# A change to a kernel

A Trainium2 kernel in raw Bass. Each change is traced through the code before it is run; then its result is given, and at the end why.

## The inputs

The reference program's inputs, by name, type and shape:

~~~text
L0_attn_x: float32 [8, 1024, 256]
L0_attn_W_attn: float32 [768, 256]
L0_attn_b_attn: float32 [768]
L0_attn_W_proj: float32 [256, 256]
L0_attn_b_proj: float32 [256]
L0_attn_rel_emb: float32 [32, 16]
L0_ffn_in_proj_w: float32 [768, 256]
L0_ffn_in_proj_b: float32 [768]
L0_ffn_out_proj_w: float32 [256, 256]
L0_ffn_out_proj_b: float32 [256]
L0_ffn_ln1_g: float32 [256]
L0_ffn_ln1_b: float32 [256]
L0_ffn_ln2_g: float32 [256]
L0_ffn_ln2_b: float32 [256]
L0_ffn_wg: float32 [256, 8]
L0_ffn_w1: float32 [8, 256, 1024]
L0_ffn_b1: float32 [8, 1024]
L0_ffn_w2: float32 [8, 1024, 256]
L0_ffn_b2: float32 [8, 256]
~~~

## The kernel

This version passes the check below. Parts that the changes do not touch are left out, as marked.

~~~python
from contextlib import ExitStack
import numpy as np
import concourse.bass as bass
from concourse import mybir
F32 = mybir.dt.float32
BF16 = mybir.dt.bfloat16
I32 = mybir.dt.int32
U32 = mybir.dt.uint32
ALU = mybir.AluOpType
ACT = mybir.ActivationFunctionType
AX = mybir.AxisListType
P = 128
B, T, C = 8, 1024, 256
S = B * T
KB = C // P
TILES = S // P
GT = 4
GW = GT * P
# ... lines 19 to 22 left out
NE = 8
FF = 1024
CAP = S // NE
AH = 16
AD = C // AH
HG = 4
# ... lines 29 to 39 left out
class Core:
    def __init__(self, nc, ctx):
        self.nc, self.ctx = nc, ctx
        self.ps = ctx.enter_context(nc.psum_tensor("banks", [P, 8, 512], F32))
        self.indirect = [ctx.enter_context(nc.semaphore(f"indirect{i}")) for i in range(16)]
    def keep(self, name, shape, dt=F32):
        return self.ctx.enter_context(self.nc.sbuf_tensor(name, shape, dt))
class Phase(ExitStack):
    def __init__(self, core, name):
        super().__init__()
        self.core, self.name, self.sems = core, name, []
    def sb(self, name, shape, dt=F32):
        return self.enter_context(self.core.nc.sbuf_tensor(f"{self.name}_{name}", shape, dt))
    def sem(self, name):
        sem = self.enter_context(self.core.nc.semaphore(f"{self.name}_{name}"))
        self.sems.append(sem)
        return sem
# ... lines 57 to 59 left out
    def _clear(self):
        for sem in self.sems:
            self.core.nc.gpsimd.sem_clear(sem)
        self.core.nc.all_engine_barrier()
def wait_apart(eng, sem, value):
    eng.wait_ge(sem, value)
    if not isinstance(value, int):
        eng.nop(nofuse=True)
def row_bcast(ap_1d, n):
    return bass.AP(tensor=ap_1d.tensor, offset=ap_1d.offset, ap=[[0, P], [1, n]])
# ... lines 70 to 74 left out
            body(it * 2 + u, u)
    for g in range(count - hi, count):
        body(g, g % 2)
def under(g, k):
# ... lines 79 to 85 stand in the diff
    core.identb = core.keep("identb", [P, P], BF16)
    core.mask = core.keep("mask", [P, 4 * P], BF16)
    core.before = core.keep("before", [P, P])
    core.ones = core.keep("ones", [P, P])
    core.winT = core.keep("winT", [P, KB, 3 * C])
    core.woutT = core.keep("woutT", [P, KB, C])
    core.wattnT = core.keep("wattnT", [P, KB, 3 * C])
    core.wprojT = core.keep("wprojT", [P, KB, C])
    core.wg = core.keep("wg", [P, KB, NE])
    core.rows = {k: core.keep("row_" + k, [P, C]) for k in
                 ("ffn_v", "ffn_out", "ln1_g", "ln1_b", "ln2_g", "ln2_b", "attn_v", "proj")}
    core.ffn_qk_b = core.keep("ffn_qk_b", [P, 4])
    core.attn_qk_b = core.keep("attn_qk_b", [P, 4])
# ... lines 99 to 104 stand in the diff
    with Phase(core, "const") as ph:
# ... lines 106 to 120 stand in the diff
        line = ph.sb("line", [AH, 2, 3 * P])
        zero = ph.sb("zero", [AH, P])
        col = ph.sb("col", [P, P], I32)
        coli = ph.sb("coli", [P, P], I32)
        colf = ph.sb("colf", [P, P])
        s_w, s_emb, s_rows, s_line, s_near, s_neard, s_flip = (
            ph.sem(x) for x in ("w", "emb", "rows", "line", "near", "neard", "flip"))
        s_pool, s_dve, s_ident, s_tps, s_tsb, s_linesb = (
            ph.sem(x) for x in ("pool", "dve", "ident", "tps", "tsb", "linesb"))
        jobs = []
        for m in range(6):
            jobs.append((m, core.winT, m * P))
        for m in range(2):
            jobs.append((6 + m, core.woutT, m * P))
        for m in range(6):
            jobs.append((8 + m, core.wattnT, m * P))
        for m in range(2):
            jobs.append((14 + m, core.wprojT, m * P))
        block = ph.block()
        @block.sync
        def _(sp):
            for k, (name, at, n) in enumerate((("L0_ffn_in_proj_w", 0, 6), ("L0_ffn_out_proj_w", 6, 2),
                                               ("L0_attn_W_attn", 8, 6), ("L0_attn_W_proj", 14, 2))):
                sp.dma_start(wraw[:, at:at + n, :], d[name].rearrange("(m p) c -> p m c", p=P)).then_inc(s_w, 16)
            with nc.allow_non_contiguous_dma("small transposed loads"):
                sp.dma_start(embT[:, :], d["L0_attn_rel_emb"].rearrange("b h -> h b")).then_inc(s_emb, 16)
                sp.dma_start(core.ffn_qk_b[:, :], d["L0_ffn_in_proj_b"][0:2 * C].rearrange("(j p) -> p j", p=P)).then_inc(s_emb, 16)
                sp.dma_start(core.attn_qk_b[:, :], d["L0_attn_b_attn"][0:2 * C].rearrange("(j p) -> p j", p=P)).then_inc(s_emb, 16)
            sp.dma_start(b1raw[:, :], d["L0_ffn_b1"].rearrange("e (k p) -> (e k) p", p=P)).then_inc(s_b1, 16)
            sp.wait_ge(s_linesb, 2)
            sp.dma_start(relrow, line[:, :, :]).then_inc(s_line, 16)
            sp.wait_ge(s_line, 16)
            for way in range(2):
                for at in range(0, AH, AH // 4):
# ... lines 155 to 171 stand in the diff
            nc.gpsimd.memset(core.ones[:, :], 1.0).then_inc(s_pool, 1)
            pool.wait_ge(s_pool, 2)
            nc.gpsimd.affine_select(out=core.ident[:, :], in_=core.ident[:, :], compare_op=ALU.not_equal, fill=1.0,
                                    base=0, pattern=[[-1, P]], channel_multiplier=1).then_inc(s_ident, 1)
            nc.gpsimd.affine_select(out=core.before[:, :], in_=core.ones[:, :], compare_op=ALU.is_gt, fill=0.0,
                                    base=0, pattern=[[1, P]], channel_multiplier=-1).then_inc(s_pool, 1)
            nc.gpsimd.iota(col[:, :], pattern=[[1, P]], base=P, channel_multiplier=-1).then_inc(s_ident, 1)
            nc.gpsimd.memset(flip[:, :], 0.0).then_inc(s_pool, 1)
            pool.wait_ge(s_pool, 4)
            nc.gpsimd.affine_select(out=flip[:, :], in_=flip[:, :], compare_op=ALU.not_equal, fill=1.0,
                                    base=1 - P, pattern=[[1, P]], channel_multiplier=1).then_inc(s_flip, 1)
            nc.gpsimd.memset(core.mhalf[:, :], -0.5).then_inc(s_pool, 1)
        @block.vector
        def _(dve):
# ... lines 186 to 191 left out
            dve.wait_ge(s_emb, 48)
            link(nc.vector.tensor_scalar(rel[:, :], embT[:, :], -1.0, embT[:, NBUCKET - 1:NBUCKET], ALU.mult, ALU.add))
            for j, (b, lo) in enumerate(order):
                hi = order[j + 1][1] if j + 1 < len(order) else 2 * P
                w, at = hi - lo, 2 * P - hi
                while w:
                    step = min(w, P)
                    nc.vector.tensor_scalar(line[:, 0, at:at + step], zero[:, 0:step], rel[:, b:b + 1], None, ALU.add)
                    at, w = at + step, w - step
                w, at = hi - lo + (hi == 2 * P), P - 1 + lo
                while w:
                    step = min(w, P)
                    nc.vector.tensor_scalar(line[:, 1, at:at + step], zero[:, 0:step], rel[:, b:b + 1], None, ALU.add)
                    at, w = at + step, w - step
            nc.vector.memset(line[:, 1, 0:P - 1], BIG).then_inc(s_linesb, 1)
            nc.vector.memset(line[:, 0, 2 * P:3 * P], BIG).then_inc(s_linesb, 1)
# ... lines 208 to 210 left out
            link(nc.vector.tensor_copy(colf[:, :], coli[:, :]))
            for h in range(FH):
                link(nc.vector.tensor_scalar(core.mask[:, h * P:(h + 1) * P], colf[:, :], 1.0, -BIG, ALU.min, ALU.mult))
            dve.wait_ge(s_rows, 16 * 9)
# ... lines 215 to 235 stand in the diff
            for dst, src, n in (("ffn_v", d["L0_ffn_in_proj_b"][2 * C:3 * C], C), ("ffn_out", d["L0_ffn_out_proj_b"], C),
                                ("ln1_g", d["L0_ffn_ln1_g"], C), ("ln1_b", d["L0_ffn_ln1_b"], C),
# ... lines 238 to 255 stand in the diff
            pe.wait_ge(s_w, 64)
            for i, (slot, _, _) in enumerate(jobs):
                if i >= 4:
                    pe.wait_ge(s_tsb, i - 3)
                for k in range(KB):
                    mm = nc.tensor.transpose(core.ps[:, i % 4, k * P:(k + 1) * P], wraw[:, slot, k * P:(k + 1) * P],
                                             core.ident[:, :])
# ... lines 263 to 281 stand in the diff
    rowsg = rows.rearrange("(p t) c -> p t c", p=P)
    with Phase(core, name) as ph:
        xin = ph.sb("xin", [P, 2, GT, C])
# ... lines 285 to 304 left out
        s_load = [ph.sem("load0"), ph.sem("load1")]
        s_store = [ph.sem("store0"), ph.sem("store1")]
        s_ahead = [ph.sem("ahead0"), ph.sem("ahead1")]
        s_xb = ph.sem("xb")
        (s_xst, s_xmv, s_xve, s_xrs, s_xn, s_xres, s_xTps, s_xTsb, s_qkps, s_qsb, s_ksb, s_vps, s_vsb,
         s_sps, s_negm, s_exp, s_rinv, s_pn, s_pTps, s_pTsb, s_ops, s_osb, s_yps, s_res, s_yst, s_ymv, s_yve, s_yrs,
         s_yn, s_ymul, s_y1, s_gx, s_lgps, s_lgT, s_lgtr, s_lgsb, s_kz, s_seed) = (ph.sem(x) for x in (
# ... lines 312 to 314 left out
        s_back, s_wback, s_cols, s_gh, s_sums, s_zeros, s_centred, s_gps, s_gate = (ph.sem(x) for x in (
            "back", "wback", "cols", "gh", "sums", "zeros", "centred", "gps", "gate"))
        bank = [core.ps[:, i, :] for i in range(8)]
# ... lines 318 to 323 left out
        def _(sp):
# ... lines 325 to 348 left out
        def _(pe):
# ... lines 350 to 549 left out
        def _(act):
# ... lines 551 to 639 left out
        def _(dve):
# ... lines 641 to 694 left out
            def q_out(n, u, j):
# ... lines 696 to 698 left out
                nc.vector.tensor_scalar(qT[:, u, j, :], bank[QK], core.ffn_qk_b[:, j:j + 1], FD ** -0.5,
                                        ALU.add, ALU.mult).then_inc(s_qsb, 1)
            def v_out(n, u, h):
# ... lines 702 to 704 left out
                nc.vector.tensor_tensor(vv[:, u, 2 * h:2 * h + 2, :], bank[VY].rearrange("p (t c) -> p t c", t=2),
                                        over(core.rows["ffn_v"][:, :], 2, 1), ALU.add).then_inc(s_vsb, 1)
# ... lines 707 to 711 left out
            def logits_out(n):
                dve.wait_ge(s_lgtr, n + 1)
                dve.wait_ge(s_yrs, n + 1)
                for t in range(GT):
                    at = GW // 2 + (t % 2 * 2 + t // 2) * NE
# ... lines 717 to 721 left out
            def gate_weights():
# ... lines 723 to 731 left out
                for i in range(2):
                    for k in range(KB):
                        nc.vector.tensor_scalar(gh[:, k, i * NE:(i + 1) * NE], core.wg[:, k, :], cols[:, 2 * i + k:2 * i + k + 1],
                                                None, ALU.mult).then_inc(s_gh, 1)
# ... lines 736 to 797 left out
        def _(pool):
# ... lines 799 to 806 left out
            def y_scale(n, u):
                pool.wait_ge(s_yn, n + 1)
                nc.gpsimd.tensor_tensor(y1[:, u, :, :], y1[:, u, :, :], over(core.rows["ln1_g"][:, :], GT, 1),
                                        ALU.mult).then_inc(s_ymul, 1)
# ... lines 811 to 849 left out
def tail(core, name, logits, rows, d, w12d, b12d, out, turn):
    nc = core.nc
    FB = FF // P
    CT = TILES // NG * 2
    MINE = (2, 5)
    with Phase(core, name) as ph:
        def tile(n, *shape, dt=F32):
            return ph.sb(n, [P, *shape], dt)
        mx, se, first, keep, loc, rank, drop, dscan, t2, t3 = (tile(n, TILES) for n in (
            "mx", "se", "first", "keep", "loc", "rank", "drop", "dscan", "t2", "t3"))
# ... lines 860 to 862 left out
        def lent(k, *shape):
            n, k = int(np.prod(shape)), int(k * ROWS)
            names = "abc"[:len(shape)]
            return flat[:, k:k + n].rearrange(f"p ({' '.join(names)}) -> p {' '.join(names)}", **dict(zip(names, shape)))
        CHUNKS = TILES // CT
# ... lines 868 to 875 stand in the diff
        ei = tile("ei", NE, dt=I32)
        rowtot = tile("rowtot", NE + 1)
        base = tile("base", NE + 1)
        s_dve, s_iota, s_dif, s_ex, s_rt, s_base, s_drt, s_dbase = (ph.sem(x) for x in (
# ... lines 880 to 883 left out
        s_zero = ph.sem("zero")
# ... lines 885 to 887 left out
        s_ib, s_ni, s_onb, s_ona, s_onm, s_ong, s_invps, s_inv = (ph.sem(x) for x in (
            "ib", "ni", "onb", "ona", "onm", "ong", "invps", "inv"))
        w12 = ph.sb("w12", [P, KB, NE * C])
        b12 = ph.sb("b12", [P, NE * C])
        s_w = ph.sem("w")
        y1 = ph.sb("y1", [P, 2, GT, C])
# ... lines 894 to 901 stand in the diff
        s_got, s_sent = core.indirect[0:2], core.indirect[2]
        got0, sent0 = turn * 16 * TILES // 2, turn * 16 * TILES
        s_tps, s_tsb, s_zps, s_sum, s_st, s_mv, s_ve, s_sd, s_inv2, s_rs, s_norm, s_scaled, s_fin, s_marked, s_seed = (
            ph.sem(x) for x in ("tps", "tsb", "zps", "sum", "st", "mv", "ve", "sd", "inv2", "rs", "norm", "scaled", "fin",
                                "marked", "seed"))
        gnow = ph.sb("gnow", [P, 2, GT])
        s_gnow, s_mine, s_y1 = ph.sem("gnow"), ph.sem("mine"), ph.sem("y1")
        bank = [core.ps[:, i, :] for i in range(8)]
# ... lines 910 to 921 left out
        def _(sp):
            def load_w1(e):
                if e >= 2:
# ... lines 925 to 947 stand in the diff
        @block.gpsimd
        def _(pool):
            nc.gpsimd.iota(ei[:, :], pattern=[[1, NE]], base=0, channel_multiplier=0).then_inc(s_iota, 1)
# ... lines 951 to 953 left out
            def gather(n):
                if n >= 2:
                    got(pool, n - 2, n % 2)
                for t in range(GT):
                    i = n * GT + t
                    pool.indirect_dma_start(xs[:, n, t, :], None, rows,
                                            bass.IndirectOffsetOnAxis(ap=inv[:, i:i + 1], axis=0)
# ... lines 961 to 968 stand in the diff
                for t in range(GT):
                    i = n * GT + t
                    pool.indirect_dma_start(out, bass.IndirectOffsetOnAxis(ap=inv[:, i:i + 1], axis=0),
# ... lines 972 to 974 left out
        def _(act):
            act.wait_ge(s_dif, 1)
            nc.scalar.activation(ex[:, :, :], dif[:, :, :], ACT.Exp).then_inc(s_ex, 1)
            def turned(e):
                for q in range(4):
                    act.wait_ge(s_etps, e * 4 + q + 1)
                    if e >= 2:
                        act.wait_ge(s_w12ps, e - 1)
                    nc.scalar.copy(w1T[e % 2][:, 2 * q:2 * q + 2, :], bank[q].rearrange("p (f c) -> p f c", f=2)
                                   ).then_inc(s_etsb, 1)
            def w12_out(e):
                act.wait_ge(s_w12ps, e + 1)
                nc.scalar.copy(w12[:, :, e * C:(e + 1) * C], bank[4 + e % 2].rearrange("p (k c) -> p k c", k=KB)
                               ).then_inc(s_w12sb, 1)
# ... lines 989 to 999 left out
            def place(n, u):
                got(act, n, u)
                if not under(n, 2):
                    act.wait_ge(s_tps, 2 * n - 2)
                act.nop(nofuse=True)
                nc.scalar.copy(y1[:, u, :, :], all_rows(n, 0, C)).then_inc(s_y1, 1)
            def xT_out(n, u):
                for k in range(KB):
                    act.wait_ge(s_tps, 2 * n + k + 1)
                    if not under(n, 2):
                        act.wait_ge(s_zps, 2 * n - 2)
                    nc.scalar.copy(xT[:, u, k, :], bank[2 * u + k]).then_inc(s_tsb, 1)
            def seeds(n, u):
                for h in range(2):
                    if not under(n, 2):
                        wait_apart(act, s_sum, 2 * n - 3 + h)
                    nc.scalar.copy(bank[4 + 2 * u + h].rearrange("p (t c) -> p t c", t=2),
                                   over(b12[:, expert(n, u)], 2, 1)).then_inc(s_seed, 1)
# ... lines 1018 to 1038 left out
            act.wait_ge(s_w, 32 if turn else 16)
# ... lines 1040 to 1058 left out
        def _(pe):
            def turn_w1(e):
                pe.wait_ge(s_w1[e % 2], e // 2 * 16 + 16)
                for q in range(4):
                    if e:
                        pe.wait_ge(s_etsb, e * 4 - 3 + q)
                    for fb in range(2 * q, 2 * q + 2):
                        for k in range(KB):
                            at = (fb % 2 * KB + k) * P
                            mm = nc.tensor.transpose(bank[q][:, at:at + P], w1[e % 2][:, k, fb * P:(fb + 1) * P],
                                                     core.ident[:, :])
# ... lines 1070 to 1082 stand in the diff
                nc.tensor.matmul(bank[6][:, 0:NE], core.before[:, :], rowtot[:, 0:NE], start=True, stop=True)
                nc.tensor.matmul(bank[6][:, NE:2 * NE], core.ones[:, :], rowtot[:, 0:NE], start=True, stop=True).then_inc(s_base, 1)
            def dropped():
                pe.wait_ge(s_drt, 1)
                nc.tensor.matmul(bank[6][:, 2 * NE:2 * NE + 1], core.before[:, :], rowtot[:, NE:NE + 1], start=True, stop=True
                                 ).then_inc(s_dbase, 1)
            def inverse():
                for q in range(CHUNKS):
# ... lines 1091 to 1093 left out
                    else:
                        pe.wait_ge(s_ong, q + 1 - sum(m < q for m in MINE))
                    for k in range(CT):
                        i = q * CT + k
# ... lines 1098 to 1103 stand in the diff
                dropped()
                turn_w1(1)
                product(0)
                turn_w1(2)
                inverse()
                for e in range(1, NE):
# ... lines 1110 to 1116 stand in the diff
                inverse()
                pe.wait_ge(s_w, 32)
            pe.wait_ge(s_inv, 1)
            for i in range(4):
                mm = nc.tensor.matmul(bank[4 + i], core.ones[:, :], w12[:, 0, 0:2 * C], start=True, stop=True)
                mm.then_inc(s_marked, 1)
            def transposes(n, u):
                pe.wait_ge(s_y1, n + 1)
                if not under(n, 2):
                    pe.wait_ge(s_tsb, 2 * n - 2)
                for k in range(KB):
# ... lines 1128 to 1130 left out
                    mm.then_inc(s_tps, 1)
            def products(n, u):
                pe.wait_ge(s_tsb, 2 * n + 2)
# ... lines 1134 to 1149 left out
        def _(dve):
# ... lines 1151 to 1203 left out
            link(V.scalar_tensor_tensor(out=t3[:, :], in0=first[:, :], scalar=float(CAP), in1=loc[:, :],
                                        op0=ALU.mult, op1=ALU.add))
            link(V.tensor_tensor(t3[:, :], t3[:, :], keep[:, :], ALU.mult))
# ... lines 1207 to 1216 left out
            for q in range(CHUNKS):
                at = slice(q * CT, (q + 1) * CT)
                V.tensor_tensor(ona[:, q, :, TILES:2 * TILES], over(af[:, at], TILES, 2),
                                over(ib_f[:, 0:TILES], CT, 1), ALU.is_equal).then_inc(s_ona, 1)
                V.tensor_tensor(onb[:, q, :, :], over(bf[:, at], P, 2), over(ib_f[:, :], CT, 1),
                                ALU.is_equal).then_inc(s_onb, 1)
                dve.wait_ge(s_ona, q + 1)
                V.tensor_tensor(ona[:, q, :, 0:TILES], ona[:, q, :, TILES:2 * TILES], over(number[:, at], TILES, 2),
                                ALU.mult).then_inc(s_onm, 1)
                if q in MINE:
                    dve.wait_ge(s_onm, q + 1)
                    V.tensor_tensor(ona[:, q, :, TILES:2 * TILES], ona[:, q, :, TILES:2 * TILES], over(gate[:, at], TILES, 2),
                                    ALU.mult).then_inc(s_mine, 1)
# ... lines 1230 to 1235 stand in the diff
                nc.vector.tensor_copy(gnow[:, u, :], gates[:, bass.ds(n * GT, GT)]).then_inc(s_gnow, 1)
                wait_apart(dve, s_gnow, n + 1)
                for h in range(2):
                    if h:
                        wait_apart(dve, s_zps, 2 * n + 2)
                    for t in (2 * h, 2 * h + 1):
                        ins = nc.vector.scalar_tensor_tensor(
                            out=row(n, t, 0, C), in0=bank[4 + 2 * u + h][:, (t % 2) * C:(t % 2 + 1) * C],
                            scalar=gnow[:, u, t:t + 1], in1=row(n, t, 0, C), op0=ALU.mult, op1=ALU.add)
# ... lines 1245 to 1255 left out
            def factors(n, u):
# ... lines 1257 to 1261 left out
                nc.vector.scalar_tensor_tensor(out=nb[:, u, :], in0=mv[:, u, :, 0], scalar=-1.0,
                                               in1=rs[:, u, :], op0=ALU.mult, op1=ALU.mult).then_inc(s_rs, 1)
            def scale(n):
                wait_apart(dve, s_norm, n + 1)
                nc.vector.tensor_tensor(all_rows(n, 0, C), all_rows(n, 0, C), over(core.rows["ln2_g"][:, :], GT, 1),
                                        ALU.mult).then_inc(s_scaled, 1)
# ... lines 1268 to 1279 left out
def attention_qkv(core, x, qd, kd, vall):
    nc = core.nc
    rows = x.rearrange("(g t p) c -> g p t c", p=P, t=GT)
    with Phase(core, "qkv") as ph:
# ... lines 1284 to 1288 left out
        s_load = [ph.sem("load0"), ph.sem("load1")]
        s_store = [ph.sem(f"store{j}") for j in range(4)]
        (s_xst, s_xmv, s_xve, s_xrs, s_xn, s_tps, s_tsb0, s_tsb1, s_qkps, s_f, s_hi, s_r, s_mid, s_lo, s_vps, s_vsb) = (
            ph.sem(x) for x in ("xst", "xmv", "xve", "xrs", "xn", "tps", "tsb0", "tsb1", "qkps", "f", "hi", "r",
                                "mid", "lo", "vps", "vsb"))
        bank = [core.ps[:, i, :] for i in range(8)]
        QK, V = (2, 3, 6, 7), (4, 5)
# ... lines 1296 to 1299 left out
        def _(sp):
            def load(n, u):
                if not under(n, 2):
                    sp.wait_ge(s_tps, 2 * (n - 1))
# ... lines 1304 to 1318 left out
        def _(pe):
            def transposes(n, u):
# ... lines 1321 to 1324 left out
                for k in range(KB):
# ... lines 1326 to 1328 left out
                    mm.then_inc(s_tps, 1)
# ... lines 1330 to 1353 left out
        def _(act):
            def xT_out(n, u):
                act.wait_ge(s_tps, 2 * n + 1)
# ... lines 1357 to 1379 left out
        def _(dve):
# ... lines 1381 to 1397 left out
            def value(n, j):
# ... lines 1399 to 1401 left out
                nc.vector.tensor_scalar(f[:, j, :], bank[QK[j]], core.attn_qk_b[:, j:j + 1],
                                        -(AD ** -0.5) if j < 2 else 1.0, ALU.add, ALU.mult).then_inc(s_f, 1)
# ... lines 1404 to 1406 left out
            def xT_out(n, u):
                dve.wait_ge(s_tps, 2 * n + 2)
# ... lines 1409 to 1441 left out
        def _(pool):
# ... lines 1443 to 1480 left out
def attention_core(core, qd, kd, neard, neardT, lowd, vall):
# ... lines 1482 to 1493 left out
    TILE = [(g, i, *GROUPS[g][i]) for g in range(NGR) for i in range(TILES_OF[g])]
# ... lines 1495 to 1502 left out
    def step_cost(s):
        half, _, ii = step(s)
# ... lines 1505 to 1514 left out
    SEQ = [x for t in range(NT) for x in
           [("step", s, t) for s in STEPS_AT[t]] + [("turn", half, t) for half in range(2) if t == TURN_AT[half]]]
    ROUND = len(SEQ)
    with Phase(core, "attn") as ph:
# ... lines 1519 to 1530 left out
        s_load = [ph.sem(f"load{i}") for i in range(3)]
        s_bT = [ph.sem(f"bT{i}") for i in range(3)]
        s_near = [ph.sem(f"near{hh}") for hh in range(HG)]
        s_part = [ph.sem("part0"), ph.sem("part1")]
        s_lowd = [ph.sem("lowd0"), ph.sem("lowd1")]
        s_row = [ph.sem("row0"), ph.sem("row1")]
        s_fin = [ph.sem("fin0"), ph.sem("fin1")]
        (s_vz, s_one, s_vb, s_bz, s_lz, s_S, s_low, s_lowT, s_chain, s_ST, s_exp, s_PV, s_Osb, s_Y, s_rinv,
         s_marked, s_seed) = (
            ph.sem(x) for x in ("vz", "one", "vb", "bz", "lz", "S", "low", "lowT", "chain", "ST", "exp", "PV", "Osb",
# ... lines 1541 to 1553 left out
        def _(sp):
# ... lines 1555 to 1570 left out
            def near(n):
                for hh in range(HG):
                    if not under(n, 1):
                        sp.wait_ge(s_low, STEPS * (n - 1) + STEPS // 2 + (hh + 1) * HALF)
                    sp.dma_start(bias[:, hh, T - 2 * P:T], neard[bass.ds(n % NHG * HG + hh, 1), :, :].rearrange(
                        "h p k -> p (h k)")).then_inc(s_near[hh], 16)
            def rows(n, u, half):
# ... lines 1578 to 1603 left out
        def _(pe):
            def free(n, k):
                for m, at in [(n, x) for x in range(k - 2, -1, -2)] + [(n - 1, x) for x in range(ROUND - 2 + k % 2, -1, -2)]:
# ... lines 1607 to 1609 left out
                    kind, x, _ = SEQ[at]
# ... lines 1611 to 1626 left out
            def tile(n, u, t):
                _, _, half, near, pieces = TILE[t]
# ... lines 1629 to 1636 left out
                at = 0
# ... lines 1638 to 1644 left out
            def weigh_v(n, u, g):
# ... lines 1646 to 1652 left out
                for i in range(TILES_OF[g]):
                    at = 0
# ... lines 1655 to 1699 left out
        def _(act):
            def seed(n, u, t):
# ... lines 1702 to 1706 left out
                near = biasT[:, u, pieces[0][0], :]
# ... lines 1708 to 1710 left out
                else:
                    nc.scalar.copy(tbank[t % 3][:, 3 * P:4 * P], bias[:, 0, 0:P])
                    nc.scalar.copy(tbank[t % 3][:, 0:3 * P], near).then_inc(s_seed, 1)
            def exps(n, u, t):
                g, i, _, _, pieces = TILE[t]
# ... lines 1716 to 1745 left out
        def _(dve):
            def minimum(n, s, k):
                half, hh, ii = step(s)
                i = half * HALF + ii
                if s < HALF * HG and ii == 0:
                    dve.wait_ge(s_near[hh], 16 * n + 16)
# ... lines 1752 to 1763 left out
            def finish(n, half, k):
# ... lines 1765 to 1768 left out
                nc.vector.tensor_tensor(
# ... lines 1770 to 1772 left out
                    over(rinv[:, half, :, :].rearrange("p i h -> p (i h)"), AD, 2), ALU.mult).then_inc(s_fin[half], 1)
# ... lines 1774 to 1795 left out
        def _(pool):
# ... lines 1797 to 1801 left out
            def parts(n, half):
# ... lines 1803 to 1806 left out
                nc.gpsimd.tensor_copy(lowp[:, half, 0, :], lowT[:, half, :]).then_inc(s_chain, 1)
                wait_apart(pool, s_chain, count + 1)
                nc.gpsimd.tensor_tensor(lowr[:, half, :], lowT[:, half, :], lowp[:, half, 0, :],
                                        ALU.subtract).then_inc(s_chain, 1)
                wait_apart(pool, s_chain, count + 2)
                nc.gpsimd.tensor_copy(lowp[:, half, 1, :], lowr[:, half, :]).then_inc(s_chain, 1)
                wait_apart(pool, s_chain, count + 3)
# ... lines 1814 to 1830 left out
def attention_out(core, x, vall, out):
    nc = core.nc
    rows, outs = (a.rearrange("(g t p) c -> g p t c", p=P, t=GT) for a in (x, out))
    with Phase(core, "proj") as ph:
# ... lines 1835 to 1837 left out
        s_load = [ph.sem("load0"), ph.sem("load1")]
        s_store = [ph.sem("store0"), ph.sem("store1")]
        s_y, s_xb, s_tps, s_tsb0, s_tsb1, s_ops, s_osb = (ph.sem(x) for x in (
            "y", "xb", "tps", "tsb0", "tsb1", "ops", "osb"))
        bank = [core.ps[:, i, :] for i in range(8)]
        block = ph.block()
        @block.sync
        def _(sp):
# ... lines 1846 to 1852 left out
        def _(pool):
            def body(n, u):
                if not under(n, 2):
                    pool.wait_ge(s_tps, 2 * (n - 1))
# ... lines 1857 to 1861 left out
        def _(pe):
            def transposes(n, u):
# ... lines 1864 to 1867 left out
                for k in range(KB):
# ... lines 1869 to 1871 left out
                    mm.then_inc(s_tps, 1)
# ... lines 1873 to 1889 left out
        def _(act):
            def yT_out(n, u):
                act.wait_ge(s_tps, 2 * n + 1)
# ... lines 1893 to 1904 left out
        def _(dve):
            def yT_out(n, u):
                dve.wait_ge(s_tps, 2 * n + 2)
                nc.vector.tensor_copy(yT[:, u, 1, :], bank[2 * u + 1]).then_inc(s_tsb1, 1)
            yT_out(0, 0)
            def body(n, u):
# ... lines 1911 to 1913 left out
                nc.vector.tensor_tensor(xr[:, u, :, :], xr[:, u, :, :], over(core.rows["proj"][:, :], GT, 1),
# ... lines 1915 to 1922 left out
def ffn(core, name, x, rows, d, w12d, b12d, out, turn):
    with Phase(core, name) as ph:
        logits = ph.sb("logits", [P, TILES, NE])
        ffn_attention(core, name + "_a", x, rows, logits, turn == 0)
        tail(core, name + "_t", logits, rows, d, w12d, b12d, out, turn)
def macaron(nc, d, out):
# ... lines 1929 to 1933 left out
    rows = scratch("rows", (S, 2 * C))
    w12d, b12d = scratch("w12d", (P, KB * NE * C)), scratch("b12d", (P, NE * C))
    qd, kd = (scratch(n, (B * C, 3, T), BF16) for n in ("qparts", "kparts"))
    relrow = scratch("relrow", (AH, 2, 3 * P))
    neard = scratch("neard", (AH, P, 2 * P))
    neardT = scratch("neardT", (AH, P, 3 * P))
# ... lines 1940 to 1946 stand in the diff
            attention_qkv(core, x1, qd, kd, vall)
            attention_core(core, qd, kd, neard, neardT, lowd, vall)
            attention_out(core, x1, vall, x2)
        ffn(core, "ffn2", x2, rows, d, w12d, b12d, y, 1)
_INS = ["L0_attn_x", "L0_attn_W_attn", "L0_attn_b_attn", "L0_attn_W_proj", "L0_attn_b_proj", "L0_attn_rel_emb",
        "L0_ffn_in_proj_w", "L0_ffn_in_proj_b", "L0_ffn_out_proj_w", "L0_ffn_out_proj_b", "L0_ffn_ln1_g",
        "L0_ffn_ln1_b", "L0_ffn_ln2_g", "L0_ffn_ln2_b", "L0_ffn_wg", "L0_ffn_w1", "L0_ffn_b1", "L0_ffn_w2",
        "L0_ffn_b2"]
# ... lines 1955 to 1971 left out
~~~

## The check

Each version is built for the chip and then run in the instruction-level simulator with its race detector on. The run must end, and the outputs must be finite and agree with the reference within bounds. A version can fail by a data race, a semaphore race, a deadlock, NaN or inf, wrong values, a read of memory that it has not written, or a refusal by the build. The simulator fills memory that was never written with NaN and refuses most reads of bytes that still belong to an earlier tile. The race detector takes semaphore waits and drains, with what follows from them, as order. Queue order serves between TensorE's matmuls and transposes, except in the row-tile case below; on another engine it does not order a compute instruction's write after an earlier compute instruction's read, whatever the distance. It also counts as data races, when nothing orders them, two engines on one PSUM bank and 32-partition quadrant, reads included; two matmuls from different row tiles of one tiling mode into one bank and quadrant; and two Pool instructions in which different Q7 cores both read or both write the same 16 partitions, the cores being counted from each operand's start partition. A wait on an engine's compute instruction covers its earlier compute instructions. Most reads of SBUF or PSUM bytes last written under another tensor's name are refused, padding included.

## Change 1, to the kernel above

~~~diff
--- before.py
+++ after.py
@@ -79,7 +79,7 @@
     return isinstance(g, int) and g < k
 def over(ap, count, at):
     return ap.unsqueeze(at).to_broadcast(list(ap.shape[:at]) + [count] + list(ap.shape[at:]))
-def prepare(core, d, relrow, neard, neardT, b12d):
+def prepare(core, d, relrow, neard, neardT):
     nc = core.nc
     FB = FF // P
     core.ident = core.keep("ident", [P, P])
@@ -99,6 +99,7 @@
     core.mhalf = core.keep("mhalf", [P, GT])
     core.gatew = core.keep("gatew", [P, 2 * KB, 32])
     core.gate_in, core.gate_row = core.keep("gate_in", [P, 1]), core.keep("gate_row", [P, NE])
+    core.b1T = core.keep("b1T", [P, NE * FB])
     core.fourth = core.keep("fourth", [P, 2 * NE])
     starts = bucket_starts()
     order = [(b, s) for b, s in enumerate(starts) if s is not None]
@@ -106,15 +107,8 @@
         wraw = ph.sb("wraw", [P, 16, C])
         hankel = ph.sb("hankel", [P, 2 * AH, 2 * P])
         toeplitz = hankel
-        w2 = ph.sb("w2", [P, NE, FB, C])
         b1raw = ph.sb("b1raw", [NE * FB, P])
-        b1T = ph.sb("b1T", [P, NE * FB])
-        acc = ph.sb("acc", [P, NE, C])
-        b2r = ph.sb("b2r", [P, NE * C])
-        b12 = ph.sb("b12", [P, NE * C])
-        s_ew = [ph.sem(f"ew{i}") for i in range(NE)]
-        s_b2, s_b1, s_chain, s_acc, s_b12ps, s_b12sb, s_kept, s_b1ps, s_b1sb = (
-            ph.sem(x) for x in ("b2", "b1", "chain", "acc", "b12ps", "b12sb", "kept", "b1ps", "b1sb"))
+        s_b1, s_b1ps, s_b1sb, s_teven, s_todd = (ph.sem(x) for x in ("b1", "b1ps", "b1sb", "teven", "todd"))
         flip = ph.sb("flip", [P, P])
         embT = ph.sb("embT", [AH, NBUCKET])
         rel = ph.sb("rel", [AH, NBUCKET])
@@ -155,17 +149,16 @@
                     src = bass.AP(tensor=relrow.tensor, offset=(at * 2 + way) * 3 * P,
                                   ap=[[1, P], [2 * 3 * P, AH // 4], [1, 2 * P]])
                     sp.dma_start(hankel[:, way * AH + at:way * AH + at + AH // 4, :], src).then_inc(s_near, 16)
-            sp.wait_ge(s_tsb, len(jobs) + AH // 2)
+            sp.wait_ge(s_teven, AH // 4)
+            sp.wait_ge(s_todd, AH // 4)
             sp.dma_start(neard.rearrange("h p k -> p h k"), toeplitz[:, 0:AH, :]).then_inc(s_neard, 16)
-            sp.wait_ge(s_tsb, len(jobs) + AH)
+            sp.wait_ge(s_teven, AH // 2)
+            sp.wait_ge(s_todd, AH // 2)
             for at, w in ((0, 2 * P), (2 * P, P)):
                 sp.dma_start(neardT[:, :, at:at + w].rearrange("h p k -> p h k"), toeplitz[:, AH:2 * AH, 0:w]
                              ).then_inc(s_neard, 16)
-            sp.wait_ge(s_b12sb, NE)
-            sp.dma_start(b12d, b12[:, :]).then_inc(s_kept, 16)
             sp.wait_ge(s_neard, 48)
             sp.wait_ge(s_rows, 16 * 9)
-            sp.wait_ge(s_kept, 16)
         @block.gpsimd
         def _(pool):
             nc.gpsimd.memset(core.ident[:, :], 0.0).then_inc(s_pool, 1)
@@ -215,21 +208,12 @@
             link(nc.vector.tensor_scalar(core.rows["ln2_g"][:, :], core.rows["ln2_g"][:, :], 0.5, None, ALU.mult))
             link(nc.vector.tensor_scalar(core.rows["ln2_b"][:, :], core.rows["ln2_b"][:, :], 0.5, None, ALU.mult))
             dve.wait_ge(s_b1ps, 1)
-            nc.vector.tensor_copy(b1T[:, :], core.ps[:, 7, 0:NE * FB]).then_inc(s_b1sb, 1)
-            dve.wait_ge(s_b1sb, 1)
-            for e in range(NE):
-                dve.wait_ge(s_ew[e], 16)
-                nc.vector.tensor_scalar(acc[:, e, :], w2[:, e, 0, :], b1T[:, e * FB:e * FB + 1], None, ALU.mult).then_inc(s_chain, 1)
-                for fb in range(1, FB):
-                    dve.wait_ge(s_chain, e * (FB - 1) + fb)
-                    nc.vector.scalar_tensor_tensor(out=acc[:, e, :], in0=w2[:, e, fb, :], scalar=b1T[:, e * FB + fb:e * FB + fb + 1],
-                                                   in1=acc[:, e, :], op0=ALU.mult, op1=ALU.add
-                                                   ).then_inc(s_chain if fb < FB - 1 else s_acc, 1)
-            dve.wait_ge(s_b2, 16)
-            for e in range(0, NE, 2):
-                dve.wait_ge(s_b12ps, e + 2)
-                nc.vector.tensor_tensor(b12[:, e * C:(e + 2) * C], core.ps[:, 4 + e // 2 % 2, :], b2r[:, e * C:(e + 2) * C],
-                                        ALU.add).then_inc(s_b12sb, 2)
+            nc.vector.tensor_copy(core.b1T[:, :], core.ps[:, 7, 0:NE * FB]).then_inc(s_b1sb, 1)
+            for i in range(len(jobs) + 1, len(jobs) + AH, 2):
+                dve.wait_ge(s_tps, i + 1)
+                h = 2 * (i - len(jobs))
+                nc.vector.tensor_copy(toeplitz[:, h:h + 2, :], core.ps[:, i % 4, :].rearrange(
+                    "p (h k) -> p h k", h=2)).then_inc(s_todd, 1)
         @block.scalar
         def _(act):
             act.dma_start(core.wg[:, :, :], d["L0_ffn_wg"].rearrange("(k p) e -> p k e", p=P)).then_inc(s_rows, 16)
@@ -238,18 +222,15 @@
                                 ("ln2_g", d["L0_ffn_ln2_g"], C), ("ln2_b", d["L0_ffn_ln2_b"], C),
                                 ("attn_v", d["L0_attn_b_attn"][2 * C:3 * C], C), ("proj", d["L0_attn_b_proj"], C)):
                 act.dma_start(core.rows[dst][:, :], row_bcast(src, n)).then_inc(s_rows, 16)
-            for e in range(NE):
-                act.dma_start(w2[:, e, :, :], d["L0_ffn_w2"][e, :, :].rearrange("(k p) c -> p k c", p=P)).then_inc(s_ew[e], 16)
-            act.dma_start(b2r[:, :], row_bcast(d["L0_ffn_b2"].rearrange("e c -> (e c)"), NE * C)).then_inc(s_b2, 16)
             for i, (_, dst, at) in enumerate(jobs):
                 act.wait_ge(s_tps, i + 1)
                 nc.scalar.copy(dst[:, :, at:at + P],
                                core.ps[:, i % 4, 0:KB * P].rearrange("p (k c) -> p k c", k=KB)).then_inc(s_tsb, 1)
-            for i in range(len(jobs), len(jobs) + AH):
+            for i in range(len(jobs), len(jobs) + AH, 2):
                 act.wait_ge(s_tps, i + 1)
                 h = 2 * (i - len(jobs))
                 nc.scalar.copy(toeplitz[:, h:h + 2, :], core.ps[:, i % 4, :].rearrange("p (h k) -> p h k", h=2)
-                               ).then_inc(s_tsb, 1)
+                               ).then_inc(s_teven, 1)
         @block.tensor
         def _(pe):
             pe.wait_ge(s_ident, 1)
@@ -263,19 +244,16 @@
                 mm.then_inc(s_tps, 1)
             pe.wait_ge(s_b1, 16)
             nc.tensor.transpose(core.ps[:, 7, 0:NE * FB], b1raw[:, :], core.ident[0:NE * FB, 0:NE * FB]).then_inc(s_b1ps, 1)
+            pe.wait_ge(s_tsb, len(jobs))
             pe.wait_ge(s_flip, 1)
-            pe.wait_ge(s_near, 16 * 8)
-            for i in range(len(jobs), len(jobs) + AH):
-                pe.wait_ge(s_tsb, i - 3)
-                h = 2 * (i - len(jobs))
+            for j in range(AH):
+                i, h = len(jobs) + j, 2 * j
+                if j % 2 == 0:
+                    pe.wait_ge(s_near, 16 * (j // 2 + 1))
+                if j >= 4:
+                    pe.wait_ge((s_teven, s_todd)[j % 2], j // 2 - 1)
                 nc.tensor.matmul(core.ps[:, i % 4, :], flip[:, :], hankel[:, h:h + 2, :], start=True,
                                  stop=True).then_inc(s_tps, 1)
-            for e in range(NE):
-                pe.wait_ge(s_acc, e + 1)
-                if e >= 4 and e % 2 == 0:
-                    pe.wait_ge(s_b12sb, e - 2)
-                nc.tensor.matmul(core.ps[:, 4 + e // 2 % 2, e % 2 * C:(e % 2 + 1) * C], core.ones[:, :], acc[:, e, :],
-                                 start=True, stop=True).then_inc(s_b12ps, 1)
 def ffn_attention(core, name, x, rows, logits, first):
     nc = core.nc
     xg = x.rearrange("(p t) c -> p (t c)", p=P)
@@ -868,8 +846,8 @@
         onb, ona = lent(0, CHUNKS, CT, P), lent(4, CHUNKS, CT, 2 * TILES)
         dif, ex, cand = (lent(8 + i / 4, TILES, NE) for i in range(3))
         hot, scan, a3, b3 = (lent(9 + i / 4, NE, TILES) for i in range(4))
-        w1 = [lent(12 + i, KB, FF) for i in range(2)]
-        w2 = [lent(14 + i, FB, C) for i in range(2)]
+        w1 = [lent(10 + i, KB, FF) for i in range(2)]
+        w2 = [lent(12 + i, FB, C) for i in range(4)]
         onest = tile("onest", TILES)
         eidx, ebase, tot, cnt, free, fend, fbeg, off = (tile(n, NE) for n in (
             "eidx", "ebase", "tot", "cnt", "free", "fend", "fbeg", "off"))
@@ -894,8 +872,10 @@
         xT = ph.sb("xT", [P, 2, KB, GW])
         w1T = [y1[:, :, :, :].rearrange("p u t c -> p (u t) c"),
                xT[:, :, :, :].rearrange("p u k (h c) -> p (u k h) c", c=C)]
-        s_w1, s_w2 = ([ph.sem(f"{x}_{i}") for i in range(2)] for x in ("w1", "w2"))
-        s_etps, s_etsb, s_w12ps, s_w12sb, s_kept = (ph.sem(x) for x in ("etps", "etsb", "w12ps", "w12sb", "kept"))
+        acc = ph.sb("acc", [P, 2, C])
+        s_w1, s_w2 = [ph.sem(f"w1_{i}") for i in range(2)], [ph.sem(f"w2_{i}") for i in range(4)]
+        s_etps, s_etsb, s_w12ps, s_w12sb, s_kept, s_chain, s_acc, s_b12ps, s_b12sb = (ph.sem(x) for x in (
+            "etps", "etsb", "w12ps", "w12sb", "kept", "chain", "acc", "b12ps", "b12sb"))
         st = ph.sb("st", [P, GT, 6])
         mv, ve, rs, nb = (ph.sb(n, s) for n, s in (("mv", [P, 2, GT, 2]), ("ve", [P, 2, GT]),
                                                    ("rs", [P, 2, GT]), ("nb", [P, 2, GT])))
@@ -925,23 +905,28 @@
                     sp.wait_ge(s_etps, 4 * (e - 1))
                 sp.dma_start(w1[e % 2], d["L0_ffn_w1"][e, :, :].rearrange("(k p) f -> p k f", p=P)).then_inc(s_w1[e % 2], 16)
             def load_w2(e):
-                if e >= 2:
-                    sp.wait_ge(s_w12ps, e - 1)
-                sp.dma_start(w2[e % 2], d["L0_ffn_w2"][e, :, :].rearrange("(k p) c -> p k c", p=P)).then_inc(s_w2[e % 2], 16)
+                if e >= 4:
+                    sp.wait_ge(s_w12ps, e - 3)
+                    sp.wait_ge(s_acc, e - 3)
+                sp.dma_start(w2[e % 4], d["L0_ffn_w2"][e, :, :].rearrange("(k p) c -> p k c", p=P)).then_inc(s_w2[e % 4], 16)
             if turn == 0:
                 load_w1(0)
                 load_w1(1)
                 load_w2(0)
+                load_w1(2)
                 load_w2(1)
-                load_w1(2)
-                sp.dma_start(b12[:, :], b12d).then_inc(s_w, 16)
-                for e in range(2, NE):
-                    if e + 1 < NE:
-                        load_w1(e + 1)
+                load_w2(2)
+                load_w1(3)
+                load_w2(3)
+                sp.dma_start(b12[:, :], row_bcast(d["L0_ffn_b2"].rearrange("e c -> (e c)"), NE * C)).then_inc(s_w, 16)
+                for e in range(4, NE):
+                    load_w1(e)
                     load_w2(e)
                 sp.wait_ge(s_w12sb, NE)
                 sp.dma_start(w12d, w12[:, :, :].rearrange("p k c -> p (k c)")).then_inc(s_kept, 16)
-                sp.wait_ge(s_kept, 16)
+                sp.wait_ge(s_b12sb, NE)
+                sp.dma_start(b12d, b12[:, :]).then_inc(s_kept, 16)
+                sp.wait_ge(s_kept, 32)
             else:
                 sp.dma_start(w12[:, :, :].rearrange("p k c -> p (k c)"), w12d).then_inc(s_w, 16)
                 sp.dma_start(b12[:, :], b12d).then_inc(s_w, 16)
@@ -961,8 +946,11 @@
                                             ).then_inc(s_got[n % 2], 16)
             pool.wait_ge(s_inv, 1)
             for n in range(NG):
-                if turn == 0 and n == 12:
-                    pool.wait_ge(s_w12ps, NE)
+                if turn == 0 and n in (10, 11):
+                    pool.wait_ge(s_etps, 4 * (n - 3))
+                if turn == 0 and n >= 12:
+                    pool.wait_ge(s_w12ps, n - 7)
+                    pool.wait_ge(s_acc, n - 7)
                 gather(n)
             for n in range(NG):
                 pool.wait_ge(s_fin, n + 1)
@@ -1070,13 +1058,13 @@
                     mm.then_inc(s_etps, 1)
             def product(e):
                 pe.wait_ge(s_etsb, e * 4 + 4)
-                pe.wait_ge(s_w2[e % 2], e // 2 * 16 + 16)
+                pe.wait_ge(s_w2[e % 4], e // 4 * 16 + 16)
                 if e >= 2:
                     pe.wait_ge(s_w12sb, e - 1)
                 for k in range(KB):
                     for fb in range(FB):
                         mm = nc.tensor.matmul(bank[4 + e % 2][:, k * C:(k + 1) * C], w1T[e % 2][:, fb, k * P:(k + 1) * P],
-                                              w2[e % 2][:, fb, :], start=(fb == 0), stop=(fb == FB - 1))
+                                              w2[e % 4][:, fb, :], start=(fb == 0), stop=(fb == FB - 1))
                 mm.then_inc(s_w12ps, 1)
             def counts():
                 pe.wait_ge(s_rt, 1)
@@ -1098,6 +1086,11 @@
                         mm = nc.tensor.matmul(bank[7][:, 0:2 * TILES], onb[:, q, k, :], ona[:, q, k, :],
                                               start=(i == 0), stop=(i == TILES - 1))
                 mm.then_inc(s_invps, 1)
+            def bias_sum(e):
+                pe.wait_ge(s_acc, e + 1)
+                if e:
+                    pe.wait_ge(s_b12sb, e)
+                nc.tensor.matmul(bank[6][:, 0:C], core.ones[:, :], acc[:, e % 2, :], start=True, stop=True).then_inc(s_b12ps, 1)
             if turn == 0:
                 counts()
                 turn_w1(0)
@@ -1110,7 +1103,10 @@
                     product(e)
                     if e + 2 < NE:
                         turn_w1(e + 2)
+                    bias_sum(e - 1)
+                bias_sum(NE - 1)
                 pe.wait_ge(s_w12sb, NE)
+                pe.wait_ge(s_b12sb, NE)
             else:
                 counts()
                 dropped()
@@ -1230,6 +1226,29 @@
             dve.wait_ge(s_invps, 1)
             V.tensor_copy(gates[:, :], bank[7][:, TILES:2 * TILES])
             V.tensor_copy(inv[:, :], bank[7][:, 0:TILES]).then_inc(s_inv, 1)
+            def bias_out(e):
+                dve.wait_ge(s_b12ps, e + 1)
+                V.tensor_tensor(b12[:, e * C:(e + 1) * C], bank[6][:, 0:C], b12[:, e * C:(e + 1) * C], ALU.add).then_inc(s_b12sb, 1)
+            def bias_product(e):
+                if e < 4:
+                    dve.wait_ge(s_w2[e], 16)
+                else:
+                    dve.wait_ge(s_w2[e % 4], 32)
+                if e >= 2:
+                    dve.wait_ge(s_b12ps, e - 1)
+                V.tensor_scalar(acc[:, e % 2, :], w2[e % 4][:, 0, :], core.b1T[:, e * FB:e * FB + 1], None, ALU.mult).then_inc(s_chain, 1)
+                for fb in range(1, FB):
+                    dve.wait_ge(s_chain, e * (FB - 1) + fb)
+                    V.scalar_tensor_tensor(out=acc[:, e % 2, :], in0=w2[e % 4][:, fb, :],
+                                           scalar=core.b1T[:, e * FB + fb:e * FB + fb + 1], in1=acc[:, e % 2, :],
+                                           op0=ALU.mult, op1=ALU.add).then_inc(s_chain if fb < FB - 1 else s_acc, 1)
+            if turn == 0:
+                dve.wait_ge(s_w, 16)
+                for e in range(NE):
+                    bias_product(e)
+                    if e:
+                        bias_out(e - 1)
+                bias_out(NE - 1)
             def sums(n, u):
                 got(dve, n, u)
                 wait_apart(dve, s_zps, 2 * n + 1)
@@ -1940,7 +1959,7 @@
     lowd = scratch("lowd", (2 * B * NHG, LOW_PARTS, HG * T // 2), BF16)
     with ExitStack() as ctx:
         core = Core(nc, ctx)
-        prepare(core, d, relrow, neard, neardT, b12d)
+        prepare(core, d, relrow, neard, neardT)
         ffn(core, "ffn1", x, rows, d, w12d, b12d, x1, 0)
         with Phase(core, "attention") as ph:
             vall = ph.sb("vall", [P, B * NHG, QB, HG * AD])
~~~

### Trace

1. The hunks in order.
 - `prepare` loses `b12d`, and `core.b1T` [P, 64] becomes a kept tensor.
 - The const phase drops `w2`, `b1T`, `acc`, `b2r`, `b12` and most of their semaphores, and gains `s_teven` and `s_todd`.
 - SP waits on those two before storing `neard` and `neardT`. The `b12d` store and its wait go.
 - DVE drops the bias chain and copies the odd Toeplitz blocks. Act keeps the even ones.
 - PE's loop over j replaces the single wait `s_near >= 16 * 8` with rising values, and its bias matmuls go.
 - In tail, `w1` moves to units 10 and 11, and `w2` becomes four slots in units 12 to 15. `acc` [P, 2, C] and `s_chain`, `s_acc`, `s_b12ps`, `s_b12sb` are new.
 - SP load order, pool gather waits, `product` slots, PE `bias_sum` on bank 6, and DVE `bias_product` and `bias_out` are new or changed.
 - The call to `prepare` follows the new signature.

2. Const phase, PSUM slots. `len(jobs)` is 16, so block j uses bank j % 4. PE first waits `s_tsb >= 16`, so Act has emptied all job banks. At j=4 it waits `s_teven >= 1` (block 0 out), at j=5 `s_todd >= 1` (block 1 out), at j=10 `s_teven >= 4` (block 6 out), and at j=15 `s_todd >= 6` (block 11 out). Each is the previous user of the bank. Act and DVE work on different banks by parity. The slots close.

3. Const phase, copies and stores. DVE runs i = 17, 19, ..., 31 and waits `s_tps >= i + 1`. Every transpose group and flip matmul adds one, from PE alone, so block j ends at 17 + j. Each copy overwrites the `hankel` columns that its own matmul has read. `neard` needs h 0 to 15, blocks 0 to 7, which is four even and four odd: `AH // 4` = 4. `neardT` needs eight of each. These close. DVE's `b1T` copy reads bank 7 after `s_b1ps`, which PE raises before the flip loop, so no cycle appears.

4. Const phase, the hankel loads. SP runs way 0 with at = 0, 4, 8, 12, then way 1 with the same. That is eight DMAs, each `.then_inc(s_near, 16)`, with no wait between them. DMA d fills h = 4d to 4d+3. PE now does `pe.wait_ge(s_near, 16 * (j // 2 + 1))` at even j: j=0 waits 16 and reads h 0 and 1, j=6 waits 64 and reads h 12 and 13, j=14 waits 128. Does 16 mean that DMA 0 has landed?

5. The destination spans 128 partitions, while the source's slowest dimension is also 128, so each DMA runs on 16 SDMA engines, and each engine adds one when its share lands. The Trainium skill's page "DMA: Bandwidth & Descriptors" says two DMAs in flight on one semaphore let a threshold be met by the later one's early increments, with stale partitions seen on chip, and that completion is not FIFO per issuing engine. With eight in flight, 16 can be made of increments from DMAs 0 and 1. Only 128 is unambiguous, and that is what the removed line waited for.

6. Is there another order between DMA 0 and the matmul at j=0? SP's wait `s_line >= 16` precedes all eight. PE's `s_tsb`, `s_flip`, `s_b1` and `s_w` come from other work. Nothing else orders them. The waits at 16 through 112 can all be met by different increments. The code elsewhere gives each in-flight slot its own semaphore (`s_near[hh]`, `s_load[...]`, and the removed `s_ew[e]`). This suspicion stays open as a fault.

7. Tail memory map. `xs[:, n, t, :]` gives units of 4 * 512 = 2048 floats, and `w1` and `w2` slots are one unit each. `onb` takes 0 to 4, `ona` 4 to 8, `dif`, `ex`, `cand` sit in unit 8, and `hot` to `b3` fill unit 9. Units 10 to 15 are free for `w1` and `w2` among the printed views.

8. Gathers over those units. n=10 waits `s_etps >= 28`, so `turn_w1(6)` has read `w1[0]`; n=11 waits 32, covering expert 7. n=12 waits `s_w12ps` and `s_acc` at 5, for expert 4 in `w2[0]`; n=15 waits 8, for expert 7. All match the last readers.

9. Loads of `w2`. `load_w2(4)` waits `s_w12ps >= 1` and `s_acc >= 1`, so product(0) and bias chain 0 are done; `load_w2(7)` waits 4 on both. Each of the four semaphores has one DMA in flight, since its previous waiters have passed. For e=4, PE and DVE both wait 32.

10. Could this hang? SP issues w1(0), w1(1), w2(0), w1(2) after etps 4, w2(1), w2(2), w1(3) after 8, w2(3), and b12. PE reaches `inverse` with experts 0 to 2 only. DVE then starts the bias chain, and PE product(1), turn 3, bias_sum(0) follow. w1(4) needs etps 12 and w2(4) needs acc 1; both arrive. At e=4 PE needs w2(4), already permitted, then turns w1(6) after etps 20, which turn_w1(4) gives at e=2. No cycle is found.

11. Bias chain. Each expert adds seven to `s_chain` and one to `s_acc`; before fb=3 of e=2, DVE waits 17 = 14 + 3. `acc[e % 2]` is rewritten after `s_b12ps >= e - 1`, so bias_sum(e-2) has read it. `bias_sum(e)` rewrites bank 6 after `s_b12sb >= e`. Its earlier use for counts is read by DVE before the instructions behind `s_acc`. `core.b1T` is written in const and ordered by the phase barrier.

12. `b12` is loaded on `s_w`, and DVE waits 16 before adding in place. SP stores it after `s_b12sb >= 8`. Act's `seeds` must follow the last addition: PE waits `s_b12sb >= NE` before the `s_marked` matmuls, but Act's wait on `s_marked` lies in lines left out. The values equal the old sum of the ones product and `b2`. Growth in tail is 2048 + 256 bytes, and the full total cannot be formed from the printed lines.

13. Weighing: the tail rewrite holds in every printed count. The const phase comes first and has a fault on every schedule the detector considers: intermediate thresholds on `s_near` with eight unordered DMAs adding to it. It would be reported on the wait itself, with a data race on `hankel` as the second reading of the same defect. The forecast is a semaphore race.

Verdict before the run: it fails with a semaphore race (chance of passing: 9 in 100).

### Result

The version failed with a semaphore race.

~~~text
SemaphoreRace: PE (I-321) waits for semaphore $125 const_near >= 16, which can be met by SP (I-63) (incremented it to 16) and also by SP (I-70) (incremented it to 128): on hardware the wait may pass after either.
~~~

## Trying a fix

Steps 4 to 6 found it. $125 `const_near` is `s_near`: the PE's wait for 16 at j=0 can be met by increments of SP's first hankel load (I-63) or its last (I-70, 128). A possible repair is one semaphore per load, which keeps the staged waits.

~~~diff
--- before.py
+++ after.py
@@ -118,6 +118,7 @@
         coli = ph.sb("coli", [P, P], I32)
         colf = ph.sb("colf", [P, P])
-        s_w, s_emb, s_rows, s_line, s_near, s_neard, s_flip = (
-            ph.sem(x) for x in ("w", "emb", "rows", "line", "near", "neard", "flip"))
+        s_w, s_emb, s_rows, s_line, s_neard, s_flip = (
+            ph.sem(x) for x in ("w", "emb", "rows", "line", "neard", "flip"))
+        s_near = [ph.sem(f"near{i}") for i in range(8)]
         s_pool, s_dve, s_ident, s_tps, s_tsb, s_linesb = (
             ph.sem(x) for x in ("pool", "dve", "ident", "tps", "tsb", "linesb"))
@@ -149,5 +150,6 @@
                     src = bass.AP(tensor=relrow.tensor, offset=(at * 2 + way) * 3 * P,
                                   ap=[[1, P], [2 * 3 * P, AH // 4], [1, 2 * P]])
-                    sp.dma_start(hankel[:, way * AH + at:way * AH + at + AH // 4, :], src).then_inc(s_near, 16)
+                    sp.dma_start(hankel[:, way * AH + at:way * AH + at + AH // 4, :], src
+                                 ).then_inc(s_near[way * 4 + at // (AH // 4)], 16)
             sp.wait_ge(s_teven, AH // 4)
             sp.wait_ge(s_todd, AH // 4)
@@ -250,5 +252,5 @@
                 i, h = len(jobs) + j, 2 * j
                 if j % 2 == 0:
-                    pe.wait_ge(s_near, 16 * (j // 2 + 1))
+                    pe.wait_ge(s_near[j // 2], 16)
                 if j >= 4:
                     pe.wait_ge((s_teven, s_todd)[j % 2], j // 2 - 1)
~~~

Load d fills h = 4d to 4d+3, and blocks 2d and 2d+1 read exactly those, so `s_near[j // 2]` reaches 16 only by the load needed. Seven more semaphores are fewer than the const phase lost. The other printed counts hold. What remains is a fault in tail that the first stop hid: a left-out user of units 10 and 11, or Act's seeds against the additions to `b12`. Passing is likelier than not. Chance of passing: 80 in 100.

The patched version passed the check.

The run confirms that one semaphore per hankel load removes the reported race; a chip was not tried. The patch cures the fault and adds no order beyond each pair of blocks waiting for its own load. It keeps the staged start and gives up only seven more semaphores. The forecast's doubts about units 10 and 11 and about Act's seeds concerned left-out lines, and the pass settles them for the simulator. The printed waits on `s_w`, `s_emb`, `s_rows` and `s_neard` in the const phase use full sums, and in tail each later load on an `s_w1` or `s_w2` semaphore is ordered after the waits on the earlier one.

## Why change 1 failed

A threshold names no particular DMA when it leaves out increments of DMAs that may be in flight together with those it counts. The Trainium skill's page "DMA: Bandwidth & Descriptors" gives the reason: the engines of a DMA finish independently, and a later DMA's increments can fill an earlier one's count. Before the change, the wait for 8 * 16 = 128 proved all eight loads. On a chip, a flip matmul could read hankel partitions that have not landed.

The trace in hindsight. The forecast was right, and steps 4 to 6 decided it; they hold. The result names the wait at 16; the partial thresholds 32 to 112 share the defect, though the message does not report them. The patched version's pass settles the doubts of steps 7 to 12: the space total by the build, and the tail's hang risk and the ordering of `seeds` after the additions to `b12` for the simulator only. Step 12 rested on left-out lines for Act's wait on `s_marked` and for space, step 11 for the DVE read of bank 6's counts, and step 7 for `ROWS` and the shape of `xs`. The step 6 comparison with `s_near[hh]` and `s_ew[e]` pointed to the repair.

To carry over. When one wait for the full sum of several in-flight DMAs on a semaphore is split into rising partial waits, check that every increment a threshold does not count is ordered after that wait, or after the increments that the wait counts. Where neither order holds, give the groups semaphores of their own or keep the wait for the full sum.
